# A change to a kernel

A Trainium2 kernel in raw Bass. Each change is traced through the code before it is run; then its result is given, and at the end why.

## The inputs

From the reference program:

~~~python
kernel_name = 'mk_adj_preln_d2_adj_r2_454f95'
~~~

The reference program's inputs, by name, type and shape:

~~~text
x: float32 [4096, 128]
adj: int32 [4096, 4096]
L0_gnn_Wq: float32 [128, 128]
L0_gnn_Wk: float32 [128, 128]
L0_gnn_Wv: float32 [128, 128]
L0_gnn_weightr: float32 [128, 128]
L0_gnn_weightd: float32 [128, 128]
L0_gnn_bias: float32 [128]
L1_gnn_weight: float32 [128, 128]
L1_gnn_weight_a1: float32 [128, 1]
L1_gnn_weight_a2: float32 [128, 1]
~~~

## The kernel

This version passes the check below. Parts that the changes do not touch are left out, as marked.

~~~python
from contextlib import ExitStack
import concourse.bass as bass
from concourse import mybir
from concourse.alu_op_type import AluOpType as ALU
F32 = mybir.dt.float32
F32R = mybir.dt.float32r
BF16 = mybir.dt.bfloat16
I32 = mybir.dt.int32
ACT = mybir.ActivationFunctionType
AX = mybir.AxisListType
P = 128
N = 4096
D = 128
HEADS = 2
DH = D // HEADS
CH = 512
NCH = N // CH
NT = N // P
# ... lines 19 to 28 stand in the diff
FIRST_UNIT, LAST_UNIT = 4, 29
TURN = LAST_UNIT + 2
FIRST_TOP, LAST_TOP = 3, 25
AHEAD = 3
def spread(count, first, last, m):
    return [v for v in range(count) if first + v * (last - first + 1) // count == m]
# ... lines 35 to 41 stand in the diff
def over_chunks(body):
    def run(engine):
        body(0, 0)
        with engine.Fori(0, (NCH - 2) // 2) as i:
            body(i * 2 + 1, 1)
            body(i * 2 + 2, 0)
        body(NCH - 1, (NCH - 1) % 2)
    return run
def build(nc, x, adj, wq, wk, wv, wo, bias, w1, a12, out):
    q_dram = nc.dram_tensor("q_scaled", (D, N), F32, kind="Internal").ap()
    f1_dram = nc.dram_tensor("f1", (NT, P), F32, kind="Internal").ap()
    x1_dram = nc.dram_tensor("x1", (P, NT, D), F32, kind="Internal").ap()
    mask_dram = nc.dram_tensor("mask", (NCH, P, TPC, N), BF16, kind="Internal").ap()
    with ExitStack() as keep:
        def sb(name, shape, dt, ctx=keep):
            return ctx.enter_context(nc.sbuf_tensor(name, shape, dt))
        shared = dict(
            values=sb("values", [P, NT, D], F32),
            mask=sb("mask_sb", [P, 2, TPC, N], BF16),
            ident=sb("ident", [P, P], F32),
            ident16=sb("ident16", [P, P], BF16),
            ones=sb("ones", [P, P], F32),
            stats=sb("stats", [P, NT, 6], F32),
            moments=sb("moments", [P, NT, 2], F32),
            rstd=sb("rstd", [P, NT], F32),
# ... lines 67 to 70 left out
        shared["nodes_ready"] = keep.enter_context(nc.semaphore("nodes_ready"))
        with ExitStack() as ctx:
            layer0(nc, ctx, shared, x, adj, wq, wk, wv, wo, bias, q_dram, mask_dram, x1_dram)
        with ExitStack() as ctx:
            layer1(nc, ctx, shared, w1, a12, mask_dram, x1_dram, f1_dram, out)
def aggregate(nc, T, tiles):
    for t in tiles:
        last = nc.vector.bn_aggr(T["moments"][:, t, :], T["stats"][:, t, :])
    return last
def norm_factors(nc, dve, T, tiles, part, chain, sqrt_done, var_ready):
    some = slice(tiles[0], tiles[-1] + 1)
    nc.vector.tensor_scalar(T["newton"][:, some], T["moments"][:, some, 1], EPS, None,
                            ALU.add).then_inc(var_ready, 1)
    dve.wait_ge(sqrt_done, part + 1)
    rstd, std, newton = T["rstd"][:, some], T["std"][:, some], T["newton"][:, some]
    chain(nc.vector.reciprocal(rstd, std))
    chain(nc.vector.tensor_tensor(std, rstd, rstd, ALU.mult))
    chain(nc.vector.tensor_tensor(std, std, newton, ALU.mult))
    chain(nc.vector.tensor_scalar(std, std, -0.5, 1.5, ALU.mult, ALU.add))
    chain(nc.vector.tensor_tensor(rstd, rstd, std, ALU.mult))
# ... lines 91 to 97 left out
def layer0(nc, ctx, T, x, adj, wq, wk, wv, wo, bias, q_dram, mask_dram, x1_dram):
    def sb(name, shape, dt):
        return ctx.enter_context(nc.sbuf_tensor(name, shape, dt))
    def sem(name):
        return ctx.enter_context(nc.semaphore("l0_" + name))
    values, mask, probs = T["values"], T["mask"], T["probs"]
    ident, ident16, ones = T["ident"], T["ident16"], T["ones"]
    spare = mask[:, 1].rearrange("p t m -> p (t m)").bitcast(F32)
    nodes = spare[:, 0:NT * D].rearrange("p (t d) -> p t d", d=D)
    centred = spare[:, NT * D:NT * D + 2 * CH].rearrange("p (b n) -> p b n", b=2)
    ht = spare[:, NT * D + 2 * CH:NT * D + 4 * CH].rearrange("p (b n) -> p b n", b=2)
    k_split = [sb(f"k_split{h}", [P, N], F32R) for h in range(HEADS)]
    k_one = [sb(f"k_one{h}", [DH + 1, N], F32R) for h in range(HEADS)]
# ... lines 111 to 115 left out
    row_max = sb("row_max", [P, HEADS, TPC, GROUPS], F32)
# ... lines 117 to 132 left out
    scores = [ctx.enter_context(nc.psum_tensor(f"scores{b}", [P, HEADS, CH], F32)) for b in range(2)]
    rough = ctx.enter_context(nc.psum_tensor("rough", [P, HEADS, CH], F32))
    weighted = ctx.enter_context(nc.psum_tensor("weighted", [P, CH], F32))
    misc = ctx.enter_context(nc.psum_tensor("misc", [P, CH], F32))
    rough_banks = [rough[:, 0, :], rough[:, 1, :], misc[:]]
    ps_t = weighted
    ps_k = [scores[0][:, 0, :], scores[0][:, 1, :]]
    ps_q, ps_v = scores[1][:, 0, :], scores[1][:, 1, :]
    x_loaded = [sem(f"x_loaded{k}") for k in range(NCH)]
    w_loaded, b_loaded = sem("w_loaded"), sem("b_loaded")
    ident_made, consts = sem("ident"), sem("consts")
    stats_done, var_ready, sqrt_done, norm_chain = sem("stats"), sem("var"), sem("sqrt"), sem("chain")
    centred_ready, turned, ht_ready = sem("centred"), sem("turned"), sem("ht")
    projected, k_high_done, k_done, q_done, v_done = (
        sem("projected"), sem("k_high"), sem("k"), sem("q"), sem("v"))
    q_stored, q_raw_loaded = sem("q_stored"), sem("q_raw")
    q_high_done, q_low_done = sem("q_high"), sem("q_low")
    adj_loaded = [sem(f"adj{s}") for s in range(STAGES)]
    mask_done, mask_stored = sem("mask"), sem("mask_stored")
    pool_converted, dve_converted = sem("pool_converted"), sem("dve_converted")
    rough_done, rough_read = sem("rough"), sem("rough_read")
    max_done, max_turned, max_row = sem("max"), sem("max_turned"), sem("max_row")
    scores_done, exp_done, pv_done = sem("scores"), sem("exp"), sem("pv")
    sum_done = [sem("sum0"), sem("sum1")]
    den_done, epilogue, out_done = sem("den"), sem("epilogue"), sem("out")
    attended_done, k_one_done = sem("attended"), sem("k_one")
    stats1_done = sem("stats1")
    x_rows_loaded, x1_stored = sem("x_rows"), sem("x1_stored")
    x_t = x.rearrange("(c p) d -> p c d", p=P)
    adj_t = adj.rearrange("(c p) m -> c p m", p=P)
    NORM_PARTS = [range(2 * TPC), range(2 * TPC, NT)]
    LAG = 2
    PER_GROUP = TPC * HEADS
    NEPI = 5
    with nc.Block() as block:
        @block.sync
        def _(sp):
# ... lines 170 to 173 left out
            def load_adjacency(c, units=range(UNITS)):
                for u in units:
                    g, j = u // TPC, u % TPC
                    if not (isinstance(c, int) and c == 0):
                        sp.wait_ge(mask_done, c * UNITS + (u - STAGES + 1))
# ... lines 179 to 182 left out
                    rows = adj_t[bass.ds(c * TPC + j, 1), :, g * CH:(g + 1) * CH]
                    sp.dma_start(staged[:, u % STAGES, :],
                                 rows.rearrange("o p m -> (o p) m")).then_inc(adj_loaded[u % STAGES], 16)
            def load_q(c):
                need(sp, q_low_done, c * HEADS)
                for h in range(HEADS):
                    for twice in range(2):
                        sp.dma_start(q_raw[twice * DH:(twice + 1) * DH, h, :],
                                     q_dram[h * DH:(h + 1) * DH, bass.ts(c, CH)]).then_inc(q_raw_loaded, 16)
# ... lines 192 to 196 left out
            def chunk(c, par):
# ... lines 198 to 200 left out
                sp.wait_ge(mask_done, (c + 1) * UNITS)
                sp.dma_start(mask_dram[bass.ds(c, 1)].rearrange("o p t m -> (o p) t m"),
                             mask[:, par]).then_inc(mask_stored, 16)
                if more:
                    load_adjacency(c + 1)
                else:
# ... lines 207 to 209 left out
                    sp.dma_start(nodes1[:, 0:before], x1_dram.rearrange("p t d -> p (t d)")[:, 0:before]
                                 ).then_inc(T["nodes_ready"], 16)
# ... lines 212 to 214 left out
            def store_x1(e):
                sp.wait_ge(epilogue, (e + 2) * NEPI)
                sp.dma_start(x1_dram[:, bass.ds(e * TPC, TPC), :],
                             y[:].rearrange("p (t d) -> p t d", t=TPC)).then_inc(x1_stored, 16)
                if isinstance(e, int) and e >= NCH - 2:
                    sp.dma_start(nodes1[:, e * CH:(e + 1) * CH], y[:]).then_inc(T["nodes_ready"], 16)
            def load_x(e):
                need(sp, x1_stored, e * 16)
                sp.dma_start(x_rows[:].rearrange("p (t d) -> p t d", t=TPC),
                             x_t[:, bass.ds(e * TPC, TPC), :]).then_inc(x_rows_loaded, 16)
# ... lines 225 to 231 left out
        def _(pool):
            nc.gpsimd.memset(ident[:], 0.0).then_inc(ident_made, 1)
# ... lines 234 to 237 left out
            nc.gpsimd.tensor_copy(ident16[:], ident[:]).then_inc(ident_made, 1)
            pool.wait_ge(ident_made, 3)
            nc.gpsimd.tensor_copy(ident_r[:], ident[:]).then_inc(ident_made, 1)
# ... lines 241 to 244 left out
            for g in range(GROUPS):
                for j in range(TPC - 1):
                    pool.wait_ge(adj_loaded[j], (g + 1) * 16)
                    need(pool, pool_converted, g * (TPC - 1) + j)
                    nc.gpsimd.tensor_scalar(mask[:, 0, j, g * CH:(g + 1) * CH], staged[:, j, :],
                                            0.0, MASKED, ALU.is_le, ALU.mult).then_inc(pool_converted, 1)
            pool.wait_ge(pool_converted, GROUPS * (TPC - 1))
            def chunk(c, par):
                for m in range(NT):
                    pool.wait_ge(exp_done, c * NT + (m + 1))
                    if m == 0:
                        need(pool, den_done, c)
                        nc.gpsimd.tensor_tensor(sums[:, 0, :], probs[:, 0, 0, :],
                                                ones[:, 0:1].broadcast_to([P, CH]), ALU.mult).then_inc(sum_done[0], 1)
# ... lines 259 to 264 left out
        def _(act):
            def round_q(c, par):
                act.wait_ge(q_raw_loaded, (c + 1) * 64)
                for h in range(HEADS):
                    nc.scalar.activation(q_high[h][:, par, :], q_raw[:, h, :],
                                         ACT.Copy).then_inc(q_high_done, 1)
            for h in range(HEADS):
                for twice in range(2):
                    act.dma_start(w_k[:, h, twice * DH:(twice + 1) * DH],
                                  wk[:, h * DH:(h + 1) * DH]).then_inc(w_loaded, 16)
            act.dma_start(w_q[:], wq).then_inc(w_loaded, 16)
            act.dma_start(w_v[:], wv).then_inc(w_loaded, 16)
            def root(part):
                tiles = NORM_PARTS[part]
                some = slice(tiles[0], tiles[-1] + 1)
                act.wait_ge(var_ready, part + 1)
                nc.scalar.activation(T["std"][:, some], T["newton"][:, some], ACT.Sqrt).then_inc(sqrt_done, 1)
            def relu_turned(k):
                act.wait_ge(turned, k + 1)
                need(act, projected, 4 * (k - 1))
                nc.scalar.activation(ht[:, k % 2, :], ps_t[:], ACT.Relu).then_inc(ht_ready, 1)
            root(0)
            relu_turned(0)
            for k in range(NCH):
                cols = slice(k * CH, (k + 1) * CH)
                for h in range(HEADS):
                    act.wait_ge(projected, 4 * k + h + 1)
                    nc.scalar.activation(k_split[h][:, cols], ps_k[h], ACT.Copy).then_inc(k_high_done, 1)
                    nc.scalar.activation(k_one[h][0:DH, cols], ps_k[h][0:DH, :],
                                         ACT.Copy).then_inc(k_one_done, 1)
                if k == 0:
                    root(1)
                act.wait_ge(projected, 4 * k + 3)
                need(act, q_stored, 16 * k)
                nc.scalar.activation(y[:], ps_q, ACT.Copy, scale=SCALE).then_inc(q_done, 1)
                act.wait_ge(q_done, k + 1)
                act.dma_start(q_dram[:, cols], y[:]).then_inc(q_stored, 16)
                if k + 1 < NCH:
                    relu_turned(k + 1)
                act.wait_ge(projected, 4 * k + 4)
                nc.scalar.activation(values[:, k * TPC:(k + 1) * TPC, :].rearrange("p t d -> p (t d)"),
                                     ps_v, ACT.Copy).then_inc(v_done, 1)
                if k == 1:
                    round_q(0, 0)
            def max_rows(c, par):
                act.wait_ge(max_turned, c + 1)
                for h in range(HEADS):
                    nc.scalar.activation(q_low[h][DH:DH + 1, par, :], rough[DH:DH + 1, h, :],
                                         ACT.Copy).then_inc(max_row, 1)
            max_rows(0, 0)
            def chunk(c, par):
                first = isinstance(c, int) and c == 0
                more = not isinstance(c, int) or c + 1 < NCH
                for m in range(NT):
# ... lines 319 to 323 left out
                    nc.scalar.activation(probs[:, m % 2], scores[m % 2][:], ACT.Exp).then_inc(exp_done, 1)
                    if m == 0 and not first:
                        act.wait_ge(pv_done, c * NT)
                        nc.scalar.activation(attended[:], weighted[:], ACT.Copy).then_inc(attended_done, 1)
# ... lines 328 to 333 left out
            nc.scalar.activation(attended[:], weighted[:], ACT.Copy).then_inc(attended_done, 1)
        @block.vector
        def _(dve):
            chain = chained(dve, norm_chain)
            nc.vector.memset(ones[:], 1.0).then_inc(consts, 1)
            nc.vector.memset(neg_max[:].bitcast(F32), 0.0).then_inc(consts, 1)
            def norm(part):
                tiles = NORM_PARTS[part]
# ... lines 342 to 350 left out
            def centre(k):
                need(dve, turned, k - 1)
                for j in range(TPC):
                    t = k * TPC + j
                    last = nc.vector.tensor_scalar(centred[:, k % 2, j * P:(j + 1) * P], nodes[:, t, :],
                                                   T["moments"][:, t, 0:1], T["rstd"][:, t:t + 1],
                                                   ALU.subtract, ALU.mult)
                last.then_inc(centred_ready, 1)
# ... lines 359 to 363 left out
            def tops(c, par, halves, m):
                summed = m == 0
                for v in halves:
# ... lines 367 to 370 left out
                    dve.wait_ge(rough_done, c * UNITS * HEADS + (v + 1))
# ... lines 372 to 378 left out
                    bank = rough_banks[v % 3]
                    nc.vector.tensor_tensor_reduce(
                        out=bank, in0=bank, in1=mask[:, par, j, g * CH:(g + 1) * CH],
                        scale=1.0, scalar=LOWEST, op0=ALU.add, op1=ALU.max,
                        accum_out=row_max[:, h, j, g:g + 1]).then_inc(rough_read, 1)
                if not summed:
                    sum_head1(c - 1, m - 1)
            def maxima(c):
                dve.wait_ge(rough_read, (c + 1) * UNITS * HEADS)
# ... lines 388 to 390 left out
                nc.vector.tensor_scalar(neg_max[:, :, DH], top[:], -1.0, None,
                                        ALU.mult).then_inc(max_done, 1)
            def lower_q(c, par):
                for h in range(HEADS):
                    dve.wait_ge(q_high_done, c * HEADS + (h + 1))
                    nc.vector.tensor_tensor(q_low[h][0:DH, par, :], q_raw[0:DH, h, :],
                                            q_high[h][0:DH, par, :].bitcast(F32),
                                            ALU.subtract).then_inc(q_low_done, 1)
            def convert_first(g):
                j = TPC - 1
                dve.wait_ge(adj_loaded[j], (g + 1) * 16)
                nc.vector.tensor_scalar(mask[:, 0, j, g * CH:(g + 1) * CH], staged[:, j, :],
                                        0.0, MASKED, ALU.is_le, ALU.mult).then_inc(dve_converted, 1)
            def top_first(v):
# ... lines 405 to 411 left out
                bank = rough_banks[v % 3]
                nc.vector.tensor_tensor_reduce(
                    out=bank, in0=bank, in1=mask[:, 0, j, g * CH:(g + 1) * CH],
                    scale=1.0, scalar=LOWEST, op0=ALU.add, op1=ALU.max,
                    accum_out=row_max[:, h, j, g:g + 1]).then_inc(rough_read, 1)
# ... lines 417 to 420 left out
            for k in range(NCH + LAG):
# ... lines 422 to 424 left out
                for h in range(HEADS):
                    if k < NCH:
                        cols = slice(k * CH, (k + 1) * CH)
                        dve.wait_ge(k_high_done, HEADS * k + h + 1)
                        nc.vector.tensor_tensor(k_split[h][DH:P, cols], ps_k[h][DH:P, :],
                                                k_split[h][DH:P, cols].bitcast(F32),
                                                ALU.subtract).then_inc(k_done, 1)
# ... lines 432 to 441 left out
            dve.wait_ge(pool_converted, GROUPS * (TPC - 1))
            dve.wait_ge(dve_converted, GROUPS)
            nc.vector.memset(pause[:], 0.0).then_inc(mask_done, UNITS)
            dve.wait_ge(consts, 2)
            maxima(0)
            nc.vector.memset(y_act[:], 0.0).then_inc(epilogue, NEPI)
# ... lines 448 to 456 left out
            def finish(e):
                before = (e + 1) * NEPI
                dve.wait_ge(den_done, e + 1)
                nc.vector.reciprocal(rden[:], misc[:, 0:HEADS * TPC]).then_inc(epilogue, 1)
                dve.wait_ge(x_rows_loaded, (e + 1) * 32)
                dve.wait_ge(out_done, e + 1)
                dve.wait_ge(epilogue, before + 1)
                for h in range(HEADS):
                    for j in range(TPC):
                        cols = slice(j * P, (j + 1) * P)
                        last = nc.vector.scalar_tensor_tensor(
                            y[:, cols], rough[:, h, cols], rden[:, h * TPC + j:h * TPC + j + 1],
                            y[:, cols] if h else bias_all[:], ALU.mult, ALU.add)
                    last.then_inc(epilogue, 1)
                    dve.wait_ge(epilogue, before + (2 + h))
                nc.vector.scalar_tensor_tensor(y_act[:], y[:], SLOPE0, y[:], ALU.mult,
                                               ALU.max).then_inc(epilogue, 1)
                dve.wait_ge(epilogue, before + 4)
                nc.vector.tensor_tensor(y[:], x_rows[:], y_act[:], ALU.add).then_inc(epilogue, 1)
                dve.wait_ge(epilogue, before + NEPI)
# ... lines 477 to 480 left out
                nc.vector.tensor_scalar(T["stats"][:, bass.ds(e * TPC, TPC), :], row_stats[:], 1.0, None,
                                        ALU.mult).then_inc(stats1_done, 1)
            def chunk(c, par):
                first = isinstance(c, int) and c == 0
# ... lines 485 to 509 left out
        def _(pe):
            pe.wait_ge(ident_made, 6)
            pe.wait_ge(consts, 2)
            pe.wait_ge(w_loaded, 16 * 6)
            pe.wait_ge(b_loaded, 16)
            def turn(k):
                pe.wait_ge(centred_ready, k + 1)
                need(pe, ht_ready, k)
                for j in range(TPC):
                    cols = slice(j * P, (j + 1) * P)
                    last = nc.tensor.transpose(ps_t[:, cols], centred[:, k % 2, cols], ident[:])
                last.then_inc(turned, 1)
            def rough_scores(c, par, v):
                u, h = v // HEADS, v % HEADS
                g, j = u // TPC, u % TPC
                if v >= 3:
                    pe.wait_ge(rough_read, c * UNITS * HEADS + (v - 2))
# ... lines 527 to 538 left out
            for k in range(NCH + LAG):
# ... lines 540 to 546 left out
                if k < NCH:
                    pe.wait_ge(ht_ready, k + 1)
                for h in range(HEADS):
                    if k < NCH:
                        need(pe, k_done, HEADS * (k - 1) + h + 1)
                        need(pe, k_one_done, HEADS * (k - 1) + h + 1)
                        nc.tensor.matmul(ps_k[h], w_k[:, h, :], ht[:, k % 2, :], start=True,
                                         stop=True).then_inc(projected, 1)
# ... lines 555 to 560 left out
                if k < NCH:
                    need(pe, q_done, k)
                    nc.tensor.matmul(ps_q, w_q[:], ht[:, k % 2, :], start=True, stop=True).then_inc(projected, 1)
                for v in halves[5:6]:
                    rough_scores(0, 0, v)
                if k < NCH:
                    need(pe, v_done, k)
                    for j in range(TPC):
                        cols = slice(j * P, (j + 1) * P)
                        last = nc.tensor.matmul(ps_v[:, cols], ht[:, k % 2, cols], w_v[:], start=True, stop=True)
                    last.then_inc(projected, 1)
# ... lines 572 to 576 left out
            def score(c, par, m):
                s = c * NT + m
                keys = slice(m * P, (m + 1) * P)
                bank = scores[m % 2]
# ... lines 581 to 586 left out
                if m == 0:
                    pe.wait_ge(mask_done, (c + 1) * UNITS)
# ... lines 589 to 595 left out
                for h in range(HEADS):
                    last = nc.tensor.matmul(bank[:, h, :], k_one[h][:, keys], q_low[h][:, par, :],
                                            start=False, stop=True)
                last.then_inc(scores_done, 1)
            def weigh(c, m):
                pe.wait_ge(exp_done, c * NT + (m + 1))
                for h in range(HEADS):
                    last = nc.tensor.matmul(weighted[h * DH:(h + 1) * DH, :],
                                            values[:, m, h * DH:(h + 1) * DH], probs[:, m % 2, h, :],
                                            start=(m == 0), stop=(m == NT - 1))
                last.then_inc(pv_done, 1)
            def denominators(e):
                pe.wait_ge(sum_done[0], (e + 1) * NT)
                pe.wait_ge(sum_done[1], (e + 1) * NT)
                pe.wait_ge(epilogue, (e + 1) * NEPI)
                for h in range(HEADS):
                    for j in range(TPC):
                        o = h * TPC + j
                        last = nc.tensor.matmul(misc[:, o:o + 1], sums[:, h, j * P:(j + 1) * P],
                                                ones[:, 0:1], start=True, stop=True)
                last.then_inc(den_done, 1)
            def project(e):
                pe.wait_ge(x_rows_loaded, (e + 1) * 32)
                for h in range(HEADS):
                    dims = slice(h * DH, (h + 1) * DH)
                    for j in range(TPC):
                        cols = slice(j * P, (j + 1) * P)
                        last = nc.tensor.matmul(rough[:, h, cols], attended[dims, cols],
                                                w_now[dims, :], start=True, stop=True)
                last.then_inc(out_done, 1)
            def chunk(c, par):
                first = isinstance(c, int) and c == 0
                more = not isinstance(c, int) or c + 1 < NCH
                for m in range(NT):
                    score(c, par, m)
                    if more:
                        if m == FIRST_UNIT:
                            pe.wait_ge(q_high_done, (c + 2) * HEADS)
                            if not first:
                                pe.wait_ge(epilogue, (c + 1) * NEPI)
# ... lines 636 to 639 left out
                    if m == 0 and not first:
                        weigh(c - 1, NT - 1)
                    if m == 1 and not first:
# ... lines 643 to 650 left out
            over_chunks(chunk)(pe)
            weigh(NCH - 1, NT - 1)
            denominators(NCH - 1)
            pe.wait_ge(attended_done, NCH)
            project(NCH - 1)
def layer1(nc, ctx, T, w1, a12, mask_dram, x1_dram, f1_dram, out):
    def sb(name, shape, dt):
        return ctx.enter_context(nc.sbuf_tensor(name, shape, dt))
    def sem(name):
        return ctx.enter_context(nc.semaphore("l1_" + name))
    values, mask = T["values"], T["mask"]
    ident, ident16, ones = T["ident"], T["ident16"], T["ones"]
    nodes = mask[:, 0].rearrange("p t m -> p (t m)").bitcast(F32)[:, 0:NT * D]
    nodes = nodes.rearrange("p (t d) -> p t d", d=D)
    x1_rows = sb("x1_rows", [P, CH], F32)
    centred = sb("centred", [P, 2, CH], F32)
    ht = sb("ht", [P, 2, CH], F32)
# ... lines 668 to 677 stand in the diff
    f1_now = sb("f1_now", [P, 2, CH], F32)
    f_col = sb("f_col", [P, NT, 2], F32)
# ... lines 680 to 687 stand in the diff
    shift_high = sb("shift_high", [P, TPC], F32R)
    ones_r = sb("ones_r", [P, P], F32R)
    sums = sb("sums1", [P, CH], F32)
    rden = sb("rden1", [P, TPC], F32)
    attended = sb("attended1", [P, CH], F32)
    result = sb("result", [P, CH], F32)
    scores = [ctx.enter_context(nc.psum_tensor(f"e{b}", [P, CH], F32)) for b in range(RING)]
    weighted = ctx.enter_context(nc.psum_tensor("weighted1", [P, CH], F32))
    misc = ctx.enter_context(nc.psum_tensor("misc1", [P, CH], F32))
# ... lines 697 to 710 stand in the diff
    top_done, shift_done, shift_turned, shift_copied = (
        sem("top"), sem("shift"), sem("shift_turned"), sem("shift_row"))
    scores_done, relu_done, arg_done, exp_done, pv_done, sum_done = (
        sem("scores"), sem("relu"), sem("arg"), sem("exp"), sem("pv"), sem("sum"))
    attended_done = sem("attended")
# ... lines 716 to 728 stand in the diff
                for j in range(TPC):
                    sp.dma_start(mask[:, 1 - par, j, :], mask_dram[bass.ds(c, 1), :, j, :]
                                 .rearrange("o p m -> (o p) m")).then_inc(mask_loaded[par][j], 16)
            def load_f1(c, par):
                need(sp, relu_done, (c - 1) * NT)
                sp.dma_start(f1_now[:, par, :], f1_dram[bass.ds(c * TPC, TPC), :]
                             .rearrange("t p -> (t p)").partition_broadcast(P)).then_inc(f1_loaded[par], 16)
            def store(e):
                sp.wait_ge(epilogue, (e + 2) * NEPI)
                sp.dma_start(out_t[:, bass.ds(e * TPC, TPC), :],
                             result[:].rearrange("p (t d) -> p t d", t=TPC)).then_inc(stored, 16)
            def load_x1(e):
                need(sp, stored, e * 16)
                sp.dma_start(x1_rows[:].rearrange("p (t d) -> p t d", t=TPC),
                             x1_dram[:, bass.ds(e * TPC, TPC), :]).then_inc(x1_loaded, 16)
            load_mask(0, 0)
            sp.wait_ge(f1_ready, 1)
            sp.dma_start(f1_dram, f1_rows[:]).then_inc(f1_stored, 16)
            sp.wait_ge(f1_stored, 16)
            load_f1(0, 0)
            def chunk(c, par):
                first = isinstance(c, int) and c == 0
# ... lines 751 to 757 stand in the diff
                    store(c - 1)
                load_x1(c)
            over_chunks(chunk)(sp)
            store(NCH - 1)
# ... lines 762 to 767 stand in the diff
                    if m == 0:
                        need(pool, den_done, c)
                        nc.gpsimd.tensor_tensor(sums[:], probs[:, 0, :],
                                                ones[:, 0:1].broadcast_to([P, CH]), ALU.mult).then_inc(sum_done, 1)
                    else:
                        pool.wait_ge(sum_done, c * NT + m)
                        nc.gpsimd.tensor_tensor(sums[:], sums[:], probs[:, m % RING, :],
                                                ALU.add).then_inc(sum_done, 1)
            over_chunks(chunk)(pool)
        @block.scalar
# ... lines 778 to 796 stand in the diff
                need(act, arg_done, c * NT + (m - RING + 1))
                nc.scalar.activation(relu[:, m % RING, :], f1_now[:, par, :], ACT.Relu,
                                     bias=f2_relu[:, m:m + 1], scale=1.0 - SLOPE1).then_inc(relu_done, 1)
            def exp_of(c, m):
                s = c * NT + m
                act.wait_ge(arg_done, s + 1)
                need(act, pv_done, s - RING + 1)
                need(act, sum_done, s - RING + 1)
                nc.scalar.activation(probs[:, m % RING, :], arg[:, m % RING, :], ACT.Exp,
# ... lines 806 to 811 stand in the diff
                for m in range(NT):
                    if m + AHEAD < NT:
                        relu_of(c, par, m + AHEAD)
                    elif more:
                        relu_of(c + 1, 1 - par, m + AHEAD - NT)
                    if more and m == LAST_TOP + 2:
                        copy_shift(c + 1, 1 - par)
                    exp_of(c, m)
                    if m == 0 and not first:
                        act.wait_ge(pv_done, c * NT)
                        nc.scalar.activation(attended[:], weighted[:], ACT.Copy).then_inc(attended_done, 1)
            over_chunks(chunk)(act)
            act.wait_ge(pv_done, NCH * NT)
            nc.scalar.activation(attended[:], weighted[:], ACT.Copy).then_inc(attended_done, 1)
# ... lines 826 to 892 stand in the diff
                    steps[0] += 1
# ... lines 894 to 912 stand in the diff
                dve.wait_ge(out_turned, e + 1)
                dve.wait_ge(x1_loaded, (e + 1) * 16)
                dve.wait_ge(epilogue, (e + 1) * NEPI + 1)
                for j in range(TPC):
                    cols = slice(j * P, (j + 1) * P)
                    last = nc.vector.scalar_tensor_tensor(result[:, cols], rows[:, cols], rden[:, j:j + 1],
                                                          x1_rows[:, cols],
                                                          ALU.mult, ALU.add)
                last.then_inc(epilogue, 1)
            def chunk(c, par):
                first = isinstance(c, int) and c == 0
                more = not isinstance(c, int) or c + 1 < NCH
                for m in range(NT):
                    if m == 6 and not first:
                        finish(c - 1)
                    tops = tops_at(m) if more else []
                    dve.wait_ge(relu_done, c * NT + (m + 1))
                    dve.wait_ge(scores_done, c * NT + (m + 1))
                    top_waits(c + 1, 1 - par, tops, tops[0] if tops else 0)
                    need(dve, exp_done, c * NT + (m - RING + 1))
                    nc.vector.tensor_tensor(arg[:, m % RING, :], scores[m % RING][:], relu[:, m % RING, :],
                                            ALU.add).then_inc(arg_done, 1)
                    for u in tops:
                        top_of(c + 1, 1 - par, u, u)
                    if more and m == LAST_TOP + 1:
                        shift_of(c + 1)
            over_chunks(chunk)(dve)
            finish(NCH - 1)
# ... lines 941 to 952 stand in the diff
                    last = nc.tensor.transpose(ps_t[k % 2][:, cols], centred[:, k % 2, cols], ident[:])
                last.then_inc(turned, 1)
            turn(0)
            for k in range(NCH):
# ... lines 957 to 975 stand in the diff
                    last = nc.tensor.matmul(rows[0:2, j * P:(j + 1) * P], shift[:, j, :], ident[:],
                                            start=True, stop=True)
                last.then_inc(shift_turned, 1)
            pe.wait_ge(h_done, NCH)
            pe.wait_ge(f_done, NCH)
            nc.tensor.transpose(rows[0:NT, 0:P], f_col[:, :, 0], ident[:]).then_inc(f1_turned, 1)
            pe.wait_ge(f1_ready, 1)
            turn_shift(0)
            def score(c, par, m):
                bank = scores[m % RING]
                if m == 0:
                    pe.wait_ge(shift_copied, c + 1)
                    for j in range(TPC):
                        pe.wait_ge(mask_loaded[par][j], mask_loads(c, par))
                need(pe, arg_done, c * NT + (m - RING + 1))
                nc.tensor.matmul(bank[:], ones_r[:], shift_row[:, par, :], start=True, stop=False)
                for j in range(TPC):
                    last = nc.tensor.matmul(bank[:, j * P:(j + 1) * P], mask[:, 1 - par, j, m * P:(m + 1) * P],
                                            ident16[:], start=False, stop=(j == TPC - 1))
                last.then_inc(scores_done, 1)
            def weigh(c, m):
                pe.wait_ge(exp_done, c * NT + (m + 1))
                nc.tensor.matmul(weighted[:], values[:, m, :], probs[:, m % RING, :], start=(m == 0),
                                 stop=(m == NT - 1)).then_inc(pv_done, 1)
            def denominators(e):
                pe.wait_ge(sum_done, (e + 1) * NT)
                pe.wait_ge(epilogue, (e + 1) * NEPI)
                for j in range(TPC):
                    last = nc.tensor.matmul(misc[:, j:j + 1], sums[:, j * P:(j + 1) * P], ones[:, 0:1],
                                            start=True, stop=True)
                last.then_inc(den_done, 1)
            def turn_out(e):
                pe.wait_ge(shift_copied, e + 1)
                for j in range(TPC):
                    cols = slice(j * P, (j + 1) * P)
                    last = nc.tensor.transpose(rows[:, cols], attended[:, cols], ident[:])
# ... lines 1012 to 1014 left out
            def chunk(c, par):
                first = isinstance(c, int) and c == 0
                more = not isinstance(c, int) or c + 1 < NCH
                for m in range(NT):
# ... lines 1019 to 1022 left out
                    if more and m == LAST_TOP + 2:
                        turn_shift(c + 1)
                    if m == 0 and not first:
                        weigh(c - 1, NT - 1)
                    if m == 1 and not first:
# ... lines 1028 to 1031 left out
                    if m == 2 and not first:
# ... lines 1033 to 1038 left out
def kernel(x, adj, L0_gnn_Wq, L0_gnn_Wk, L0_gnn_Wv, L0_gnn_weightr, L0_gnn_weightd, L0_gnn_bias,
# ... lines 1040 to 1043 left out
    arrays = dict(
# ... lines 1045 to 1048 left out
        bias=np.ascontiguousarray(L0_gnn_bias), w1=np.ascontiguousarray(L1_gnn_weight),
# ... lines 1050 to 1057 left out
~~~

## The check

Each version is built for the chip and then run in the instruction-level simulator with its race detector on. The run must end, and the outputs must be finite and agree with the reference within bounds. A version can fail by a data race, a semaphore race, a deadlock, NaN or inf, wrong values, a read of memory that it has not written, or a refusal by the build. The simulator fills memory that was never written with NaN and refuses most reads of bytes that still belong to an earlier tile. The race detector takes semaphore waits and drains, with what follows from them, as order. Queue order serves between TensorE's matmuls and transposes, except in the row-tile case below; on another engine it does not order a compute instruction's write after an earlier compute instruction's read, whatever the distance. It also counts as data races, when nothing orders them, two engines on one PSUM bank and 32-partition quadrant, reads included; two matmuls from different row tiles of one tiling mode into one bank and quadrant; and two Pool instructions in which different Q7 cores both read or both write the same 16 partitions, the cores being counted from each operand's start partition. A wait on an engine's compute instruction covers its earlier compute instructions. Most reads of SBUF or PSUM bytes last written under another tensor's name are refused, padding included.

## Change 1, to the kernel above

~~~diff
--- before.py
+++ after.py
@@ -19,10 +19,13 @@
 TPC = CH // P
 GROUPS = N // CH
 UNITS = TPC * GROUPS
+WIDE = 2 * CH
+WIDES = N // WIDE
 STAGES = 4
 EPS = 1e-5
 MASKED = -float(2 ** 53)
 SCALE = float(DH) ** -0.5
+FACTOR_STEPS = 5
 SLOPE0 = 0.01
 SLOPE1 = 0.2
 LOWEST = -3.0e38
@@ -35,7 +38,7 @@
 def halves_at(m):
     return spread(HEADS * UNITS, FIRST_UNIT, LAST_UNIT, m)
 def tops_at(m):
-    return spread(UNITS, FIRST_TOP, LAST_TOP, m)
+    return spread(TPC * WIDES, FIRST_TOP, LAST_TOP, m)
 def need(engine, semaphore, value):
     if not isinstance(value, int) or value > 0:
         engine.wait_ge(semaphore, value)
@@ -668,10 +671,9 @@
     RING = 4
     probs = T["probs"][:].rearrange("p a b n -> p (a b) n")
     relu = sb("relu", [P, RING, CH], F32)
-    w_h = sb("w_h", [P, D], F32)
+    w_hf = sb("w_hf", [P, D + 2], F32)
     w_ht = sb("w_ht", [P, D], F32)
     a_col = sb("a_col", [P, 2], F32)
-    w_f = sb("w_f", [P, 2], F32)
     w_f2all = sb("w_f2all", [P, P], F32)
     f1_rows = sb("f1_rows", [NT, P], F32)
     f2_all = sb("f2_all", [P, N], F32)
@@ -680,8 +682,9 @@
     f2_relu = sb("f2_relu", [P, NT], F32)
     f2_exp = sb("f2_exp", [P, NT], F32)
     arg = sb("arg", [P, RING, CH], F32)
-    junk = sb("junk", [P, 4, CH], BF16)
-    row_max = sb("row_max1", [P, TPC, GROUPS], F32)
+    junk = sb("junk", [P, 4, WIDE], BF16)
+    row_max = sb("row_max1", [P, TPC, WIDES], F32)
+    f1_slope = sb("f1_slope", [P, NT], F32)
     tops = sb("tops", [P, 4, TPC], F32)
     shift = sb("shift", [P, TPC, 2], F32)
     shift_row = sb("shift_row", [P, 2, CH], F32R)
@@ -697,14 +700,17 @@
     rows = ctx.enter_context(nc.psum_tensor("rows", [P, CH], F32))
     ps_f = ctx.enter_context(nc.psum_tensor("ps_f", [P, CH], F32))
     ps_t = [weighted, misc]
-    ps_h, ps_f2 = rows, scores[0]
+    ps_hf = [[rows, ps_f], [scores[1], scores[2]]]
+    ps_hf = [[bank[:, 0:2 * (D + 2)].rearrange("p (t w) -> p t w", w=D + 2) for bank in pair] for pair in ps_hf]
+    ps_f2 = [scores[0], scores[3]]
     f1_turned, f1_ready, f1_stored = sem("f1_turned"), sem("f1_ready"), sem("f1_stored")
     f1_loaded = [sem("f1_loaded0"), sem("f1_loaded1")]
     x1_loaded, stored = sem("x1"), sem("stored")
     w_loaded, consts, w_turned, w_copied, w_folded = (
         sem("w_loaded"), sem("consts"), sem("w_turned"), sem("w_copied"), sem("w_folded"))
     stats_done, var_ready, sqrt_done, norm_chain = sem("stats"), sem("var"), sem("sqrt"), sem("chain")
-    centred_ready, turned, ht_ready = sem("centred"), sem("turned"), sem("ht")
+    centred_ready = [sem("centred0"), sem("centred1")]
+    turned, ht_ready = sem("turned"), sem("ht")
     projected, h_done, f_done, all_done = sem("projected"), sem("h"), sem("f"), sem("all")
     f_scaled = sem("f_scaled")
     mask_loaded = [[sem(f"mask{par}{j}") for j in range(TPC)] for par in range(2)]
@@ -716,13 +722,13 @@
     den_done, epilogue, out_turned = sem("den"), sem("epilogue"), sem("out_turned")
     def mask_loads(c, par):
         return (c + (2 - par)) // 2 * 16
-    NSH = 7
+    NSH = 6
     NEPI = 2
     out_t = out.rearrange("(t p) d -> p t d", p=P)
     with nc.Block() as block:
         @block.sync
         def _(sp):
-            sp.dma_start(w_h[:], w1).then_inc(w_loaded, 16)
+            sp.dma_start(w_hf[:, 0:D], w1).then_inc(w_loaded, 16)
             sp.dma_start(a_col[:], a12).then_inc(w_loaded, 16)
             def load_mask(c, par):
                 need(sp, scores_done, (c - 1) * NT)
@@ -751,7 +757,8 @@
                 more = not isinstance(c, int) or c + 1 < NCH
                 if more:
                     if first:
-                        sp.wait_ge(centred_ready, NCH)
+                        for b in range(2):
+                            sp.wait_ge(centred_ready[b], NCH // 2)
                     load_mask(c + 1, 1 - par)
                     load_f1(c + 1, 1 - par)
                 if not first:
@@ -762,6 +769,19 @@
             sp.wait_ge(stored, 16 * NCH)
         @block.gpsimd
         def _(pool):
+            nc.gpsimd.memset(ones_r[:].bitcast(F32), 1.0).then_inc(consts, 1)
+            nc.gpsimd.memset(shift_row[:].bitcast(F32), 0.0).then_inc(consts, 1)
+            nc.gpsimd.memset(result[:], 0.0).then_inc(epilogue, NEPI)
+            pool.wait_ge(T["nodes_ready"], 48)
+            pool.wait_ge(norm_chain, FACTOR_STEPS)
+            for k in range(1, NCH):
+                need(pool, turned, k - 1)
+                for j in range(TPC):
+                    t = k * TPC + j
+                    last = nc.gpsimd.tensor_scalar(centred[:, k % 2, j * P:(j + 1) * P], nodes[:, t, :],
+                                                   T["moments"][:, t, 0:1], T["rstd"][:, t:t + 1],
+                                                   ALU.subtract, ALU.mult)
+                last.then_inc(centred_ready[k % 2], 1)
             def chunk(c, par):
                 for m in range(NT):
                     pool.wait_ge(exp_done, c * NT + (m + 1))
@@ -778,19 +798,27 @@
         def _(act):
             act.wait_ge(var_ready, 1)
             nc.scalar.activation(T["std"][:], T["newton"][:], ACT.Sqrt).then_inc(sqrt_done, 1)
+            def relu_turned(k):
+                act.wait_ge(turned, k + 1)
+                need(act, projected, 2 * (k - 1))
+                nc.scalar.activation(ht[:, k % 2, :], ps_t[k % 2][:], ACT.Relu).then_inc(ht_ready, 1)
+            relu_turned(0)
             for k in range(NCH):
                 cols = slice(k * CH, (k + 1) * CH)
-                act.wait_ge(turned, k + 1)
-                need(act, projected, 3 * (k - 1))
-                nc.scalar.activation(ht[:, k % 2, :], ps_t[k % 2][:], ACT.Relu).then_inc(ht_ready, 1)
-                act.wait_ge(projected, 3 * k + 3)
-                nc.scalar.activation(f2_all[:, cols], ps_f2[:], ACT.Copy).then_inc(all_done, 1)
+                if k + 1 < NCH:
+                    relu_turned(k + 1)
+                act.wait_ge(projected, 2 * k + 1)
+                nc.scalar.activation(f2_all[:, cols], ps_f2[k % 2][:], ACT.Copy).then_inc(all_done, 1)
+                act.wait_ge(projected, 2 * k + 2)
+                for pair in range(2):
+                    tiles = slice(k * TPC + 2 * pair, k * TPC + 2 * pair + 2)
+                    last = nc.scalar.activation(values[:, tiles, :], ps_hf[k % 2][pair][:, :, 0:D], ACT.Copy)
+                last.then_inc(h_done, 1)
             def copy_shift(c, par):
                 act.wait_ge(shift_turned, c + 1)
                 nc.scalar.activation(shift_row[0:2, par, :], rows[0:2, :], ACT.Copy).then_inc(shift_copied, 1)
             act.wait_ge(consts, 2)
-            copy_shift(0, 0)
-            act.wait_ge(f_scaled, 2)
+            act.wait_ge(f_scaled, 3)
             def relu_of(c, par, m):
                 if m == 0:
                     act.wait_ge(f1_loaded[par], mask_loads(c, par))
@@ -806,6 +834,7 @@
                                      bias=f2_exp[:, m:m + 1]).then_inc(exp_done, 1)
             for m in range(AHEAD):
                 relu_of(0, 0, m)
+            copy_shift(0, 0)
             def chunk(c, par):
                 first = isinstance(c, int) and c == 0
                 more = not isinstance(c, int) or c + 1 < NCH
@@ -826,67 +855,56 @@
         @block.vector
         def _(dve):
             chain = chained(dve, norm_chain)
-            nc.vector.memset(ones_r[:].bitcast(F32), 1.0).then_inc(consts, 1)
-            nc.vector.memset(shift_row[:].bitcast(F32), 0.0).then_inc(consts, 1)
             aggregate(nc, T, range(NT - TPC, NT)).then_inc(stats_done, 1)
             dve.wait_ge(stats_done, 1)
             norm_factors(nc, dve, T, range(NT), 0, chain, sqrt_done, var_ready)
+            dve.wait_ge(T["nodes_ready"], 48)
+            for t in range(TPC):
+                last = nc.vector.tensor_scalar(centred[:, 0, t * P:(t + 1) * P], nodes[:, t, :],
+                                               T["moments"][:, t, 0:1], T["rstd"][:, t:t + 1],
+                                               ALU.subtract, ALU.mult)
+            last.then_inc(centred_ready[0], 1)
             dve.wait_ge(w_turned, 1)
             nc.vector.tensor_copy(w_ht[:], rows[:, 0:P]).then_inc(w_copied, 1)
             dve.wait_ge(w_turned, 2)
-            nc.vector.tensor_copy(w_f[:], ps_f[:, 0:2]).then_inc(w_copied, 1)
+            nc.vector.tensor_copy(w_hf[:, D:D + 2], ps_f[:, 0:2]).then_inc(w_copied, 1)
             dve.wait_ge(w_copied, 2)
-            nc.vector.tensor_scalar(w_f2all[:], ones[:], w_f[:, 1:2], None, ALU.mult).then_inc(w_folded, 1)
-            def centre(k):
-                need(dve, turned, k - 1)
-                for j in range(TPC):
-                    t = k * TPC + j
-                    last = nc.vector.tensor_scalar(centred[:, k % 2, j * P:(j + 1) * P], nodes[:, t, :],
-                                                   T["moments"][:, t, 0:1], T["rstd"][:, t:t + 1],
-                                                   ALU.subtract, ALU.mult)
-                last.then_inc(centred_ready, 1)
+            nc.vector.tensor_scalar(w_f2all[:], ones[:], w_hf[:, D + 1:D + 2], None,
+                                    ALU.mult).then_inc(w_folded, 1)
             def top_waits(c, par, units, first):
                 for u in units:
-                    if u % GROUPS == 0:
-                        dve.wait_ge(mask_loaded[par][u // GROUPS], mask_loads(c, par))
+                    if u % WIDES == 0:
+                        dve.wait_ge(mask_loaded[par][u // WIDES], mask_loads(c, par))
                 if units:
-                    need(dve, top_done, c * UNITS + (first + len(units) - 4))
+                    need(dve, top_done, c * TPC * WIDES + (first + len(units) - 4))
             def top_of(c, par, u, slot):
-                j, g = u // GROUPS, u % GROUPS
+                j, g = u // WIDES, u % WIDES
                 nc.vector.tensor_tensor_reduce(
-                    out=junk[:, slot % 4, :], in0=f2_all[:, g * CH:(g + 1) * CH],
-                    in1=mask[:, 1 - par, j, g * CH:(g + 1) * CH],
+                    out=junk[:, slot % 4, :], in0=f2_all[:, g * WIDE:(g + 1) * WIDE],
+                    in1=mask[:, 1 - par, j, g * WIDE:(g + 1) * WIDE],
                     scale=1.0, scalar=LOWEST, op0=ALU.add, op1=ALU.max,
                     accum_out=row_max[:, j, g:g + 1]).then_inc(top_done, 1)
-            dve.wait_ge(T["nodes_ready"], 48)
-            centre(0)
-            centre(1)
+            def tops_first(g, tiles):
+                dve.wait_ge(all_done, (g + 1) * (WIDE // CH))
+                for j in tiles:
+                    top_waits(0, 0, [j * WIDES + g], g * TPC + j)
+                    top_of(0, 0, j * WIDES + g, g * TPC + j)
             for k in range(NCH):
-                tiles = slice(k * TPC, (k + 1) * TPC)
-                dve.wait_ge(projected, 3 * k + 1)
-                nc.vector.tensor_copy(values[:, tiles, :].rearrange("p t d -> p (t d)"),
-                                      ps_h[:]).then_inc(h_done, 1)
-                dve.wait_ge(projected, 3 * k + 2)
-                nc.vector.tensor_copy(f_col[:, tiles, :].rearrange("p t f -> p (t f)"),
-                                      ps_f[:, 0:2 * TPC]).then_inc(f_done, 1)
-                if k + 2 < NCH:
-                    centre(k + 2)
-                if k > 0:
-                    dve.wait_ge(all_done, k)
-                    for j in range(TPC):
-                        u = j * GROUPS + k - 1
-                        top_waits(0, 0, [u], (k - 1) * TPC + j)
-                        top_of(0, 0, u, (k - 1) * TPC + j)
-            dve.wait_ge(f1_turned, 1)
-            nc.vector.tensor_copy(f1_rows[:], rows[0:NT, 0:P]).then_inc(f1_ready, 1)
-            dve.wait_ge(all_done, NCH)
-            for j in range(TPC):
-                u = j * GROUPS + GROUPS - 1
-                top_waits(0, 0, [u], (GROUPS - 1) * TPC + j)
-                top_of(0, 0, u, (GROUPS - 1) * TPC + j)
+                dve.wait_ge(h_done, k + 1)
+                for pair in range(2):
+                    tiles = slice(k * TPC + 2 * pair, k * TPC + 2 * pair + 2)
+                    last = nc.vector.tensor_copy(f_col[:, tiles, :], ps_hf[k % 2][pair][:, :, D:D + 2])
+                last.then_inc(f_done, 1)
+                if k > 1:
+                    tops_first(k // 2 - 1, range(TPC // 2) if k % 2 == 0 else range(TPC // 2, TPC))
             dve.wait_ge(f_done, NCH)
             nc.vector.tensor_scalar(f2_relu[:], f_col[:, :, 1], 1.0 - SLOPE1, None, ALU.mult).then_inc(f_scaled, 1)
             nc.vector.tensor_scalar(f2_exp[:], f_col[:, :, 1], SLOPE1, None, ALU.mult).then_inc(f_scaled, 1)
+            nc.vector.tensor_scalar(f1_slope[:], f_col[:, :, 0], SLOPE1, None, ALU.mult).then_inc(f_scaled, 1)
+            dve.wait_ge(f1_turned, 1)
+            nc.vector.tensor_copy(f1_rows[:], rows[0:NT, 0:P]).then_inc(f1_ready, 1)
+            tops_first(WIDES - 1, range(TPC))
+            dve.wait_ge(f_scaled, 3)
             def shift_of(c):
                 steps = [0]
                 def step(instruction):
@@ -894,19 +912,18 @@
                     instruction.then_inc(shift_done, 1)
                     dve.wait_ge(shift_done, c * NSH + steps[0])
                 f1 = f_col[:, bass.ds(c * TPC, TPC), 0]
-                dve.wait_ge(top_done, (c + 1) * UNITS)
+                dve.wait_ge(top_done, (c + 1) * TPC * WIDES)
                 step(nc.vector.tensor_reduce(tops[:, 0, :], row_max[:], AX.X, ALU.max))
                 step(nc.vector.tensor_tensor(tops[:, 1, :], tops[:, 0, :], f1, ALU.add))
                 step(nc.vector.scalar_tensor_tensor(tops[:, 2, :], tops[:, 1, :], SLOPE1, tops[:, 1, :],
                                                     ALU.mult, ALU.max))
-                step(nc.vector.tensor_scalar(tops[:, 3, :], f1, SLOPE1, None, ALU.mult))
-                step(nc.vector.tensor_tensor(tops[:, 0, :], tops[:, 3, :], tops[:, 2, :], ALU.subtract))
+                step(nc.vector.tensor_tensor(tops[:, 0, :], f1_slope[:, bass.ds(c * TPC, TPC)], tops[:, 2, :],
+                                             ALU.subtract))
                 step(nc.vector.tensor_copy(shift_high[:], tops[:, 0, :]))
                 nc.vector.tensor_copy(shift[:, :, 0], shift_high[:].bitcast(F32))
                 nc.vector.tensor_tensor(shift[:, :, 1], tops[:, 0, :], shift_high[:].bitcast(F32),
                                         ALU.subtract).then_inc(shift_done, 1)
             shift_of(0)
-            nc.vector.memset(result[:], 0.0).then_inc(epilogue, NEPI)
             def finish(e):
                 dve.wait_ge(den_done, e + 1)
                 nc.vector.reciprocal(rden[:], misc[:, 0:TPC]).then_inc(epilogue, 1)
@@ -941,12 +958,12 @@
         @block.tensor
         def _(pe):
             pe.wait_ge(w_loaded, 32)
-            nc.tensor.transpose(rows[:, 0:P], w_h[:], ident[:]).then_inc(w_turned, 1)
+            nc.tensor.transpose(rows[:, 0:P], w_hf[:, 0:D], ident[:]).then_inc(w_turned, 1)
             pe.wait_ge(w_copied, 1)
             nc.tensor.matmul(ps_f[:, 0:2], w_ht[:], a_col[:], start=True, stop=True).then_inc(w_turned, 1)
             pe.wait_ge(w_folded, 1)
             def turn(k):
-                pe.wait_ge(centred_ready, k + 1)
+                pe.wait_ge(centred_ready[k % 2], k // 2 + 1)
                 need(pe, ht_ready, k - 1)
                 for j in range(TPC):
                     cols = slice(j * P, (j + 1) * P)
@@ -957,19 +974,15 @@
                 if k + 1 < NCH:
                     turn(k + 1)
                 pe.wait_ge(ht_ready, k + 1)
-                need(pe, h_done, k)
-                for j in range(TPC):
-                    cols = slice(j * P, (j + 1) * P)
-                    last = nc.tensor.matmul(ps_h[:, cols], ht[:, k % 2, cols], w_h[:], start=True, stop=True)
+                need(pe, all_done, k - 1)
+                nc.tensor.matmul(ps_f2[k % 2][:], w_f2all[:], ht[:, k % 2, :], start=True,
+                                 stop=True).then_inc(projected, 1)
+                need(pe, h_done, k - 1)
+                need(pe, f_done, k - 1)
+                for j in range(TPC):
+                    last = nc.tensor.matmul(ps_hf[k % 2][j // 2][:, j % 2, :], ht[:, k % 2, j * P:(j + 1) * P],
+                                            w_hf[:], start=True, stop=True)
                 last.then_inc(projected, 1)
-                need(pe, f_done, k)
-                for j in range(TPC):
-                    last = nc.tensor.matmul(ps_f[:, 2 * j:2 * j + 2], ht[:, k % 2, j * P:(j + 1) * P], w_f[:],
-                                            start=True, stop=True)
-                last.then_inc(projected, 1)
-                need(pe, all_done, k)
-                nc.tensor.matmul(ps_f2[:], w_f2all[:], ht[:, k % 2, :], start=True,
-                                 stop=True).then_inc(projected, 1)
             def turn_shift(c):
                 pe.wait_ge(shift_done, (c + 1) * NSH)
                 for j in range(TPC):
~~~

### Trace

1. Hunks in order.
   - Constants: WIDE=1024, WIDES=4, FACTOR_STEPS=5. `tops_at` spreads 16 units instead of 32.
   - SBUF: `w_h` and `w_f` merge into `w_hf` [P,130]. `junk` is widened, `row_max` becomes [P,4,4], and `f1_slope` is new.
   - PSUM: `ps_hf` = [[rows, ps_f],[scores1, scores2]], viewed as [P,2,130]. `ps_f2` = scores0/scores3.
   - Semaphores: `centred_ready` becomes a pair. NSH goes 7→6.
   - SP: loads `w_hf[:, 0:D]` and waits for both centred semaphores.
   - Pool: takes the `ones_r`, `shift_row` and `result` memsets and centring of k=1..7.
   - ACT: `relu_turned` runs one ahead. ACT now copies `values` (`h_done`), waits `f_scaled` 3, and calls `copy_shift(0,0)` later.
   - DVE: centres k=0, writes the `w_hf` tail, copies `f_col`, runs `tops_first` and writes `f1_slope`. `shift_of` loses a step.
   - PE: transposes from `w_hf`, uses split waits, and issues two projections per k instead of three.

2. Space. `junk` goes from 4096 to 8192 bytes, `row_max` from 128 to 64, `f1_slope` adds 128, and `w_hf` at 520 equals 512+8. Growth is 4160 bytes. The large printed tensors are mask 65536, values 16384, f2_all 16384, then relu, arg, probs and junk at 8192 each. With the rest they come to about 158 KiB, far under the roughly 208 KiB usable per partition. PSUM still has four scores banks plus weighted, misc, rows and ps_f: eight banks.

3. Who writes `w_hf`? The DMA writes columns 0:128 and PE waits `w_loaded` 32. DVE writes 128:130 after `w_turned` 2. The fold reads column 129 after `w_copied` 2, and PE waits `w_folded` before any use as a 130-wide operand. The transpose reads 0:128 only, disjoint from the DVE write. Closed.

4. Pool inputs. Does `norm_chain` reach exactly 5 when rstd is final? The printed `norm_factors` has five `chain(...)` calls, the fifth writing `rstd`. The helper `chained` lies in omitted lines. Each link uses this semaphore, and the printed calls give 5 if each counts one. The moments were written by earlier DVE instructions, which that wait covers. Nodes are covered by `pool.wait_ge(T["nodes_ready"], 48)`. A Pool `tensor_scalar` touches SBUF only here, and its scalars are [P,1] fp32 slices. Every operand starts at partition 0, so each Q7 core stays on its own 16 partitions.

5. Is the mixed-engine `centred_ready` a semaphore race? Semaphore 0 gets DVE k=0, then Pool k=2,4,6. Pool k=2 needs `turned` ≥1, which follows PE's wait for semaphore 0 ≥1, so only the DVE increment can meet it. Semaphore 1 gets Pool k=1,3,5,7. `turn(1)` waits 1, and Pool k=3 needs `turned` 2. For k=6, `turn` waits semaphore 0 ≥4 and the slot's prior read is covered by `turned` ≥5. For k=7, semaphore 1 ≥4. SP waits 4 on both before `load_mask(1,1)` overwrites `mask[:,0]`, so every nodes read is complete.

6. Pool memsets. `consts` reaches 2 from Pool alone. ACT waits 2 before `copy_shift`, so the zeroing precedes its rows 0:2 write. PE reads `ones_r` after `shift_copied` ≥1, which carries that order. `epilogue` gets 2 from Pool. DVE's first increment in `finish(0)` follows `den_done`, before which PE waited `epilogue` 2, so DVE's wait for 3 is unambiguous. `result` is written by DVE after that chain, and `store(0)` waits 4.

7. Projection loop.
   - k=0: PE turns 0 and 1, waits `ht_ready` 1, writes scores0 (`projected` 1), then rows/ps_f (`projected` 2).
   - ACT has done relu 0, does relu 1 after `turned` 2, copies scores0 after 1 and rows/ps_f after 2, and gives `h_done` 1.
   - DVE waits `h_done` 1, then reads columns 128:130 and gives `f_done` 1.
   - k=2: PE needs `all_done` 1, `h_done` 1 and `f_done` 1 before reusing scores0, rows and ps_f.
   - k=7: it needs 6 of each, the k=5 reads.
   - `relu_turned(k+1)` needs `projected` 2k, so both readers of ht from k−1 are complete. `turn(k+1)` needs `ht_ready` k, so ps_t from k−1 has been read.

8. Is there a bank conflict between ACT and DVE on `ps_hf`? Both read the same banks, and the Trainium skill's PSUM page counts read against read as a collision. `dve.wait_ge(h_done, k + 1)` puts DVE after both ACT copies of k. ACT's next copies use the other pair, and its return to this pair follows PE's `f_done` wait. PE at k+1 writes other banks. Closed.

9. Matmul widths: output is 130 fp32 columns at offsets 0 and 130, so 260 ≤ 512 in one bank. Both have start=True and nothing accumulates; the PSUM page says `first_mm` clears bits and not data, so the first tile's values stay.

10. Cycle check. At k=0 PE needs `centred_ready[1]` from Pool, which waits only nodes and the norm chain. DVE's chain needs ACT's Sqrt, which needs `var_ready`. In iteration k, DVE's `tops_first(k//2-1)` needs at most `all_done` k, already passed by `h_done` k. No cycle appears.

11. Tops. k=2: g=0, tiles 0,1, slots 0,1; k=3: tiles 2,3; k=6/7: g=2, and g=3 after the loop. `all_done` reaches 2, 4, 6, 8. For g=0, u=4j and the wait is `mask_loaded[0][j]`. Slot 4 needs `top_done` 1, and slot 15 needs 12. The total is 16 = TPC*WIDES. In the steady state u goes 0..15 with m = 3+v*23//16, from 3 to 24, and `shift_of` at m=26 waits (c+2)*16 with row c+1. Every row slice is 1024 wide in SBUF, so no bank limit applies. `row_max` is overwritten only after the reduce's step wait.

12. `shift_of` steps: reduce 1, add 2, max 3, subtract 4, copy 5, final 6 = NSH. Step 4 overwrites `tops[:,0]`, whose reader, step 2, was waited for. `f1_slope` is covered by `dve.wait_ge(f_scaled, 3)`. The next chunk's reduce follows a `top_done` wait on later DVE work, covering the last read.

13. End of setup. DVE issues three `f_scaled` increments, and ACT waits 3 before its biases. PE transposes f1 into rows after `h_done` 8 and `f_done` 8, so rows is free. DVE copies it, PE waits `f1_ready`, and later shift turns follow. ACT's three early relus need the f1 load, which needs DVE's `f1_ready`; DVE waits for none of them before that. PE's first score reuses scores0..3: scores1/2 are free by `h_done` and `f_done`, and scores0/3 because `shift_copied` 1 covers ACT's earlier copies.

14. Weighing. No fault was found. The riskiest new access is the ACT/DVE sharing of the `ps_hf` banks, closed by `dve.wait_ge(h_done, k + 1)` together with PE's `need(pe, f_done, k - 1)`. The remaining doubt is the unseen `chained` helper and the legality of Pool's pointer scalars. The forecast is that the version passes.

Verdict before the run: it passes the check (chance of passing: 88 in 100).

### Result

The version passed the check.

## Why change 1 passed

A near version failed with a data race:

~~~text
PsumBankConflict: PSUM bank conflict (core 0): Activation READ(rows) and the earlier DVE READ(rows) both use PSUM bank 6, partitions 0-31, and nothing orders them: the earlier instruction is DVE instruction #1895 and engine Activation is only synchronized with DVE instructions through #1894.
Prior Instruction I-9703 : DVE TensorCopy wait:S[l1_projected]>=2 out=[dt.float32@f_col_set:[[64, 128], [1, 4]]] in=[dt.float32@rows_set+128:[[512, 128], [130, 2], [1, 2]]] 
Current Instruction I-8666 : ACT Activation wait:S[l1_projected]>=2 out=[dt.float32@values_set:[[4096, 128], [1, 256]]] in=[dt.float32@rows_set:[[512, 128], [130, 2], [1, 128]], 0, 1, 0] func=ActivationFunctionType.Copy 
~~~

From that version to this one:

~~~diff
--- before.py
+++ after.py
@@ -885,17 +885,17 @@
                     scale=1.0, scalar=LOWEST, op0=ALU.add, op1=ALU.max,
                     accum_out=row_max[:, j, g:g + 1]).then_inc(top_done, 1)
-            def tops_first(g):
+            def tops_first(g, tiles):
                 dve.wait_ge(all_done, (g + 1) * (WIDE // CH))
-                for j in range(TPC):
+                for j in tiles:
                     top_waits(0, 0, [j * WIDES + g], g * TPC + j)
                     top_of(0, 0, j * WIDES + g, g * TPC + j)
             for k in range(NCH):
-                dve.wait_ge(projected, 2 * k + 2)
+                dve.wait_ge(h_done, k + 1)
                 for pair in range(2):
                     tiles = slice(k * TPC + 2 * pair, k * TPC + 2 * pair + 2)
                     last = nc.vector.tensor_copy(f_col[:, tiles, :], ps_hf[k % 2][pair][:, :, D:D + 2])
                 last.then_inc(f_done, 1)
-                if k > 1 and k % 2 == 0:
-                    tops_first(k // 2 - 1)
+                if k > 1:
+                    tops_first(k // 2 - 1, range(TPC // 2) if k % 2 == 0 else range(TPC // 2, TPC))
             dve.wait_ge(f_done, NCH)
             nc.vector.tensor_scalar(f2_relu[:], f_col[:, :, 1], 1.0 - SLOPE1, None, ALU.mult).then_inc(f_scaled, 1)
@@ -904,5 +904,5 @@
             dve.wait_ge(f1_turned, 1)
             nc.vector.tensor_copy(f1_rows[:], rows[0:NT, 0:P]).then_inc(f1_ready, 1)
-            tops_first(WIDES - 1)
+            tops_first(WIDES - 1, range(TPC))
             dve.wait_ge(f_scaled, 3)
             def shift_of(c):
~~~

The easiest place to break was the new sharing of the `ps_hf` banks. ACT copies columns `0:D` of each tile into `values`, and DVE copies columns `D:D + 2` of the same tiles into `f_col`. The columns are disjoint, but the banks and quadrants are the same, and the rule, stated by the check and by the PSUM page of the Trainium skill, counts two reads by different engines as a conflict.

`dve.wait_ge(h_done, k + 1)` keeps them apart. `h_done` is incremented by ACT's second copy of iteration k, so both ACT reads are finished before DVE's first. In the other direction, ACT returns to the pair only after `projected` 2k+2, and PE issues that only after `need(pe, f_done, k - 1)`, which covers DVE's reads two iterations earlier.

The near version had `dve.wait_ge(projected, 2 * k + 2)` instead. Its message shows both sides at `wait:S[l1_projected]>=2`, that is k=0: I-9703 reads `rows_set+128` on DVE, I-8666 reads `rows_set` on ACT, both bank 6, "nothing orders them". Both engines were released by the same PE increment. The other edit between the versions, splitting `tops_first` over even and odd k, plays no part in that message.

On a chip. No chip run of this version is shown, and a pass in the simulator leaves that open.

The trace in hindsight. The forecast was right. Step 8 decided it: it named the read-read conflict and both lines that close it.

The range "from 3 to 24" in step 11 holds when recounted: with `3 + v*23//16` and v=15, 345//16 = 21, so the units run from m=3 to m=24.

Step 4 rested on the left-out helper `chained`, and step 14 left that and Pool's pointer scalars open. The pass settles, in the simulator and build, that `FACTOR_STEPS = 5` suffices and that the Pool `tensor_scalar` is accepted.

To carry over. When one PSUM tile's columns are split between a ScalarE reader and a VectorE reader, check that one reader waits on the other's completion, not merely on the matmul that releases both, and that the matmul reusing the bank waits for the later reader.
